# A change to a kernel

A Trainium2 kernel in Tile for eight cores. Each change is traced through the code before it is run; then its result is given, and at the end why.

## The inputs

From the reference program:

~~~python
kernel_name = 'mk_adaln_d2_jaxref_r8_197e6f'
~~~

The reference program's inputs, by name, type and shape, before any split over the cores:

~~~text
L0_attn_x: bfloat16 [16, 256, 128]
L0_attn_Wqkv: bfloat16 [128, 384]
L0_attn_bqkv: bfloat16 [384]
L0_attn_Wout: bfloat16 [128, 128]
L0_attn_bout: bfloat16 [128]
L0_attn_rel_emb: bfloat16 [511, 8]
L0_ffn_router_w: bfloat16 [128, 16]
L0_ffn_router_b: bfloat16 [16]
L0_ffn_gate_up_proj: bfloat16 [16, 128, 256]
L0_ffn_gate_up_bias: bfloat16 [16, 256]
L0_ffn_down_proj: bfloat16 [16, 128, 128]
L0_ffn_down_bias: bfloat16 [16, 128]
L0_c: bfloat16 [16, 128]
L0_wmod: bfloat16 [128, 768]
L1_attn_Wk: bfloat16 [128, 1024]
L1_attn_Wv: bfloat16 [128, 1024]
L1_attn_Wo: bfloat16 [1024, 128]
L1_attn_gate: bfloat16 [16, 2]
L1_attn_freqs: bfloat16 [16, 64]
L1_ffn_W_r: bfloat16 [128, 128]
L1_ffn_W_k: bfloat16 [128, 128]
L1_ffn_W_v: bfloat16 [128, 128]
L1_ffn_mu_r: bfloat16 [128]
L1_ffn_mu_k: bfloat16 [128]
L1_c: bfloat16 [16, 128]
L1_wmod: bfloat16 [128, 768]
~~~

## The kernel

This version passes the check below. Parts that the changes do not touch are left out, as marked.

~~~python
import math
import concourse.bass as bass
import concourse.tile as tile
from concourse import mybir
F = mybir.ActivationFunctionType
A = mybir.AluOpType
AX = mybir.AxisListType
dt = mybir.dt
F32, BF, HF, I32, I16 = dt.float32, dt.bfloat16, dt.float16, dt.int32, dt.int16
S8 = (("core_a", "core_b", "hbm"), None, None)
def input_shard_spec():
    return {
        "L0_attn_x": S8,
        "L0_c": S8[:2],
        "L1_c": S8[:2],
    }
MAGIC = 12582912.0
CPH = 10.0 / (2.0 * math.pi)
TWO_PI = 6.2831850
ALPHA = 1.702
SILU_CAP = (7.0 * ALPHA) / (1.0 + math.exp(-7.0 * ALPHA))
def bc(ap, shape):
    return ap.to_broadcast(shape)
def kernel(tc, ins, outs):
    nc = tc.nc
    V, G, S, T = nc.vector, nc.gpsimd, nc.scalar, nc.tensor
    out = outs[0]
    from contextlib import ExitStack
    with ExitStack() as es:
        es.enter_context(nc.allow_non_contiguous_dma(reason="small strided loads"))
        cp = es.enter_context(tc.sbuf_pool(name="const", bufs=1))
        wk = es.enter_context(tc.sbuf_pool(name="work", bufs=2))
        pm = es.enter_context(tc.psum_pool(name="pm", bufs=2))
        def cst(shape, d, name):
            return cp.tile(shape, d, name=name)
        def after(later, earlier):
            tc.add_manual_dep(
                later.ins, earlier.ins.name,
                mybir.DependencyInfo(mybir.DependencyClass.NoSync, mybir.DependencyReason.DATA),
                reason="activation table order",
            )
        def mid(shape, d=F32):
            return pm.tile(shape, d, name="m", tag="m")
# ... lines 44 to 88 left out
        for q in range(4):
            es_ = slice(q * 4, q * 4 + 4)
            ld(out=guw[:, es_, :], in_=ins["L0_ffn_gate_up_proj"][es_, :, :].rearrange("e h f -> h e f"))
            ld(out=dnw[:, es_, :], in_=ins["L0_ffn_down_proj"][es_, :, :].rearrange("e i h -> i e h"))
        ld(out=gbc[:], in_=ins["L1_attn_gate"].rearrange("h g -> (h g)").partition_broadcast(128))
        ld(out=wv1[:], in_=ins["L1_attn_Wv"][:, :])
        ld(out=wo1[:], in_=ins["L1_attn_Wo"].rearrange("(k p) m -> p k m", p=128))
        ld(out=wk1[:], in_=ins["L1_attn_Wk"][:, :])
        region = ExitStack()
        region.enter_context(tc.manual_schedule(engines={mybir.EngineType.PE, mybir.EngineType.DVE, mybir.EngineType.Activation, mybir.EngineType.Pool}))
        pa = region.enter_context(tc.psum_pool(name="pa", bufs=1))
        def bank(tag, shape=(128, 512), d=F32):
            return pa.tile(list(shape), d, name=tag, tag=tag, bufs=4 if tag == "t" else 2)
        def pre_s(shape, d=F32):
            return bank("s", shape, d)
        def pre_t(shape, d=F32):
            return bank("s", shape, d)
        dm = cst([128, 512], BF, "dm")
        idb = cst([128, 128], BF, "idb")
        idh = cst([128, 128], HF, "idh")
        idf = cst([128, 128], F32, "idf")
        mhalf = cst([128, 2], F32, "mhalf")
        sel = cst([128, 4, 32], BF, "sel")
        ones_row = cst([1, 128], BF, "ones_row")
        wqp = cst([128, 16, 32], BF, "wqp")
        wkp = cst([128, 16, 32], BF, "wkp")
        bqp = cst([1, 16, 32], BF, "bqp")
        bkp = cst([1, 16, 32], BF, "bkp")
        rt = cst([128, 512], BF, "rt")
        qpi = cst([128, 1], F32, "qpi")
        shift = cst([128, 1], F32, "shift")
        hm = cst([128, 4], HF, "hm")
        magic = cst([128, 1], F32, "magic")
        mpad = [cst([128, 2, 4, 32], HF, f"mpad{i}") for i in range(4)]
        vaug = cst([128, 4, 16, 9], HF, "vaug")
        sT = cst([128, 512], HF, "sT")
        pidx = cst([128, 1], I32, "pidx")
        qmi = cst([128, 1], I32, "qmi")
        qmask = cst([128, 1], F32, "qmask")
        def ident(t):
            G.affine_select(out=t[:], in_=t[:], pattern=[[-1, 128]], compare_op=A.not_equal, fill=1.0, base=0, channel_multiplier=1)
        V.memset(dm[:], 0.0)
        V.memset(idf[:], 0.0)
        ident(idf)
        V.memset(mhalf[:], -0.5)
        for t in (wqp, wkp, bqp, bkp):
            V.memset(t[:], 0.0)
        V.memset(bkp[:, :, 24:25], 1.0)
        V.memset(idb[:], 0.0)
        ident(idb)
        V.memset(sel[:], 0.0)
        for o in (8, 16):
            G.affine_select(out=sel[0:8], in_=sel[0:8], pattern=[[0, 4], [-1, 32]], compare_op=A.not_equal, fill=1.0, base=o, channel_multiplier=1)
        G.iota(out=pidx[:], pattern=[[0, 1]], base=0, channel_multiplier=1)
        V.memset(ones_row[:], 1.0)
        V.memset(rt[:], 0.0)
        V.tensor_scalar(qmi[:], pidx[:], 3, 3, A.logical_shift_right, A.bitwise_and)
        V.tensor_scalar(qmask[:], qmi[:], 2.0, -1.0, A.is_equal, A.mult)
        pw_ = mid([128, 512])
        def warm(n):
            for _ in range(n):
                T.matmul(pw_[:], dm[:, 0:128], dm[:], start=True, stop=True)
        def rsqrt(y, v):
            return G.tensor_tensor(y, v, mhalf[:], A.pow)
        modt = cst([128, 2, 6, 2], F32, "modt")
        modl = [modt[:, l] for l in range(2)]
        gcol = cst([128, 2, 2, 2], F32, "gcol")
        grow = cst([128, 2, 2, 2, 128], F32, "grow")
        scT3 = cst([128, 3, 4], BF, "scT3")
        gsg = cst([128, 2, 2, 2], F32, "gsg")
        gch = cst([128, 2, 2, 2], HF, "gch")
        def mod_mm(p, l, chs):
            for ch in chs:
                for k in range(3):
                    T.matmul(p[:, l, ch, :], wm[l][:, ch * 128 : ch * 128 + 128], scT3[:, k, 2 * l : 2 * l + 2], start=(k == 0), stop=(k == 2))
        def mod_first(p):
            V.tensor_copy(modt[:, 0, 0:2, :], p[:, 0, 0:2, :])
            V.tensor_scalar(modt[:, 0, 1, :], modt[:, 0, 1, :], 1.0, None, A.add)
        def mod_rest(p):
            V.tensor_copy(modt[:, 0, 2:6, :], p[:, 0, 2:6, :])
            V.tensor_copy(modt[:, 1], p[:, 1])
            raw = modt[:, :, 2::3, :]
            V.tensor_scalar(modt[:, 1, 1, :], modt[:, 1, 1, :], CPH, CPH, A.mult, A.add)
            V.tensor_scalar(gsg[:], raw, 0.0, 2.0, A.is_ge, A.mult)
            V.scalar_tensor_tensor(gcol[:], raw, -1.0, raw, A.mult, A.max)
            V.tensor_scalar(modt[:, :, 4, :], modt[:, :, 4, :], 1.0, None, A.add)
            V.tensor_scalar(gsg[:], gsg[:], -1.0, None, A.add)
            V.tensor_scalar(modt[:, 1, 0, :], modt[:, 1, 0, :], CPH, None, A.mult)
            V.scalar_tensor_tensor(gch[:], gcol[:], 0.25, gsg[:], A.max, A.mult)
        def gate_rows(l, alloc):
            p = alloc([128, 2, 2, 128])
            for w in range(2):
                for b in range(2):
                    T.matmul(p[:, w, b, :], bc(gch[:, l, w, b : b + 1], [128, 128]), idh[:], start=True, stop=True)
            V.tensor_copy(grow[:, l], p[:])
        def ln_tiles():
            mv = wk.tile([128, 2, 2], F32, name="mv", tag="mv")
            st = wk.tile([128, 2, 6], F32, name="st", tag="st")
            return mv, st
        def ln_bn(src, b, i, mv, st):
            V.bn_stats(st[:, i, :], src[:, 2 * b + i, :])
        def ln_ag(i, mv, st):
            V.bn_aggr(mv[:, i, :], st[:, i, :])
        def ln_rs(mv):
            ve = wk.tile([128, 2], F32, name="ve", tag="ve")
            V.tensor_scalar(ve[:], mv[:, :, 1], 1e-5, None, A.add)
            rs = wk.tile([128, 2], F32, name="rs", tag="rs")
            rsqrt(rs[:], ve[:])
            return mv, rs
        def ln_stats(src, b):
            mv, st = ln_tiles()
            for i in range(2):
                ln_bn(src, b, i, mv, st)
            for i in range(2):
                ln_ag(i, mv, st)
            return ln_rs(mv)
        def ln_norm(src, b, mv, rs):
            xn = wk.tile([128, 2, 128], F32, name="xn", tag="xn")
            for i in range(2):
                V.tensor_scalar(xn[:, i, :], src[:, 2 * b + i, :], mv[:, i, 0:1], rs[:, i : i + 1], A.subtract, A.mult)
            return xn
        def ln_T(xn, alloc):
            pt = alloc([128, 256])
            for i in range(2):
                T.transpose(pt[:, i * 128 : i * 128 + 128], xn[:, i, :], idf[:])
            return pt
        def ln_out(pt, hT, l, j, off, b):
            S.activation(
                hT[:, b, off : off + 256], pt[:], F.Identity,
                scale=modl[l][:, 3 * j + 1, b : b + 1], bias=modl[l][:, 3 * j, b : b + 1],
            )
        def layernorm(src, hT, l, j, off, b, alloc):
            ln_out(ln_T(ln_norm(src, b, *ln_stats(src, b)), alloc), hT, l, j, off, b)
        hT = cst([128, 2, 256], HF, "hT")
        hlo = cst([128, 2, 256], HF, "hlo")
        hlof = hlo[:].rearrange("p b t -> p (b t)")
        hTf = hT[:].rearrange("p b t -> p (b t)")
        scf = cst([4, 128], F32, "scf")
        scr = cst([128, 4], F32, "scr")
        bcol = cst([128, 8], F32, "bcol")
        bqm = cst([128, 4], F32, "bqm")
        S.activation(scf[:], cc[:], F.Silu)
        S.preload_act_table(F.Exp)
        warm(8)
        psc = pre_s([128, 4])
        T.transpose(psc[:], scf[:], idf[0:4, 0:4])
        warm(3)
# ... lines 236 to 250 left out
        r1 = ln_rs(t1_[0])
        pma = pre_s([128, 2, 6, 2])
        mod_mm(pma, 0, (0, 1))
        def slots(dst, src, idx, cp_):
            s = src.rearrange("p (h d) -> p h d", d=8)
            for k in idx:
                cp_(dst[:, :, 8 * k : 8 * k + 8], s)
        slots(bqp, bqk[:, 0:128], (0, 1, 2), G.tensor_copy)
        slots(bkp, bqk[:, 128:256], (0, 2), G.tensor_copy)
        slots(wqp, wqkv[:, 0:128], (0, 1, 2), S.copy)
        xn0 = ln_norm(xin, 0, *r0)
        pt0 = ln_T(xn0, pre_t)
        mod_first(pma)
        slots(wkp, wqkv[:, 128:256], (0, 2), V.tensor_copy)
        xn1 = ln_norm(xin, 1, *r1)
        pt1 = ln_T(xn1, pre_t)
        prel = pre_s([8, 256], BF)
        for t in range(2):
            T.transpose(prel[:, t * 128 : t * 128 + 128], rel[:, t, :], idb[:])
        pb = pre_t([128, 8])
        for g in range(4):
            gs = slice(4 * g, 4 * g + 4)
            T.matmul(pb[:, g : g + 1], bqp[:, gs, :], ones_row[:, 0:1], start=True, stop=True)
            T.matmul(pb[:, 4 + g : 5 + g], bkp[:, gs, :], ones_row[:, 0:1], start=True, stop=True)
        warm(3)
        hf = [wk.tile([128, 256], F32, name="hf", tag="hf") for _ in range(2)]
        for b, pt in enumerate((pt0, pt1)):
            S.activation(hf[b][:], pt[:], F.Identity, scale=modl[0][:, 1, b : b + 1], bias=modl[0][:, 0, b : b + 1])
        V.tensor_copy(rt[0:8, 1:256], prel[:, 0:255])
        V.tensor_copy(hT[:, 0, :], hf[0][:])
        V.tensor_copy(hT[:, 1, :], hf[1][:])
        V.tensor_copy(rt[0:8, 257:512], prel[:, 0:255])
        for b in range(2):
            V.tensor_tensor(hlo[:, b, :], hf[b][:], hT[:, b, :], A.subtract)
        V.tensor_copy(bcol[:], pb[:])
        V.tensor_scalar(bqm[:], bcol[:, 0:4], qmask[:], None, A.mult)
        for t in mpad:
            G.memset(t[:], 0.0)
        V.memset(idh[:], 0.0)
        ident(idh)
        G.memset(vaug[:, :, :, 8:9], 1.0)
        V.memset(sT[:], 0.0)
        V.memset(qpi[:], TWO_PI / 4.0)
        V.memset(magic[:], MAGIC)
        V.memset(shift[:], -60.0)
        G.memset(hm[:], 1.0)
        G.affine_select(out=hm[:], in_=hm[:], pattern=[[-32, 4]], compare_op=A.is_ge, fill=0.0, base=0, channel_multiplier=1)
        G.affine_select(out=hm[:], in_=hm[:], pattern=[[32, 4]], compare_op=A.is_ge, fill=0.0, base=31, channel_multiplier=-1)
        bvcf = cst([128, 1], F32, "bvcf")
        xr = cst([128, 4, 128], F32, "xr")
        tinc = cst([128, 128], BF, "tinc")
        tstr = cst([128, 128], BF, "tstr")
        onesm = cst([128, 128], BF, "onesm")
        ti = cst([128, 2], I32, "ti")
        tcol = cst([128, 2], F32, "tcol")
        tp1 = cst([128, 2], F32, "tp1")
        invs = cst([128, 2], F32, "invs")
        gpos = cst([128, 16], F32, "gpos")
        gass = cst([128, 16], F32, "gass")
        gb = cst([128, 16, 2], F32, "gb")
        dnb2 = cst([16, 128], BF, "dnb2")
        qT = cst([128, 4, 512], HF, "qT")
        kT = cst([128, 4, 512], HF, "kT")
        qA = cst([128, 4, 512], HF, "qA")
        kS = cst([128, 4, 2, 4, 64], HF, "kS")
        attnT = cst([128, 2, 256], HF, "attnT")
        x2 = cst([128, 4, 128], F32, "x2")
        scale = 1.0 / math.sqrt(8.0)
        rot = cst([128, 2, 2, 1024], HF, "rot")
        wvp = cst([128, 16, 64], HF, "wvp")
        wva = cst([128, 16, 64], HF, "wva")
        wog = cst([128, 2, 8, 128], HF, "wog")
        woutg = cst([128, 2, 128], HF, "woutg")
        boutg = cst([1, 2, 128], HF, "boutg")
        hT2 = cst([128, 2, 256], HF, "hT2")
        exps = []
        lg = cst([128, 4, 16], F32, "lg")
        m8 = cst([128, 4, 8], F32, "m8")
# ... lines 329 to 334 left out
        def router_a(b, alloc):
            bs = slice(2 * b, 2 * b + 2)
            pl = alloc([128, 2, 16])
            for i in range(2):
                T.matmul(pl[:, i, :], ones_row[:, 0:128], rb[:], start=True, stop=False)
                T.matmul(pl[:, i, :], hT2[:, b, i * 128 : i * 128 + 128], rw[:], start=False, stop=True)
            V.tensor_copy(lg[:, bs], pl[:])
            for i in range(2 * b, 2 * b + 2):
                V.max(m8[:, i, :], lg[:, i, :])
        def router_b(b):
            bs = slice(2 * b, 2 * b + 2)
            V.tensor_tensor(ldf[:, bs], lg[:, bs], bc(m8[:, bs, 0:1], [128, 2, 16]), A.subtract)
            if b == 0:
                exps.append(S.activation(le[:, bs], ldf[:, bs], F.Exp))
            else:
                V.tensor_scalar(ldf[:, bs], ldf[:, bs], -1.0, None, A.add)
                exps.append(S.activation(le[:, bs], ldf[:, bs], F.Silu))
                V.reciprocal(ldf[:, bs], ldf[:, bs])
                V.tensor_tensor(le[:, bs], le[:, bs], ldf[:, bs], A.mult)
                V.tensor_scalar(ldf[:, bs], le[:, bs], -1.0, 1.0, A.mult, A.add)
                V.reciprocal(ldf[:, bs], ldf[:, bs])
                V.tensor_tensor(le[:, bs], le[:, bs], ldf[:, bs], A.mult)
            V.tensor_tensor(msk[:, bs], lg[:, bs], bc(m8[:, bs, 3:4], [128, 2, 16]), A.is_ge)
        def router_c(b):
            bs = slice(2 * b, 2 * b + 2)
            V.tensor_tensor(le[:, bs], le[:, bs], msk[:, bs], A.mult)
            V.reduce_sum(ls[:, bs], le[:, bs], AX.X)
            V.tensor_scalar(ls[:, bs], ls[:, bs], ALPHA, None, A.mult)
            V.reciprocal(lr[:, bs, 0], ls[:, bs])
            V.tensor_tensor(sc[:, bs], le[:, bs], bc(lr[:, bs], [128, 2, 16]), A.mult)
        def router_d(b, alloc):
            p = alloc([16, 256], HF)
            for i in range(2):
                T.transpose(p[:, i * 128 : i * 128 + 128], sc[:, 2 * b + i, :], idh[:])
            V.tensor_copy(sT[0:16, b * 256 : b * 256 + 256], p[:])
        if True:
            def proj(g):
                gs = slice(4 * g, 4 * g + 4)
                pq = bank("s")
                T.matmul(pq[:], wqp[:, gs, :], hTf, start=True, stop=False)
                T.matmul(pq[:], wqp[:, gs, :], hlof, start=False, stop=True)
                pk = bank("s")
                T.matmul(pk[:], sel[:], rt[:], start=True, stop=False)
                T.matmul(pk[:], wkp[:, gs, :], hTf, start=False, stop=False)
                T.matmul(pk[:], wkp[:, gs, :], hlof, start=False, stop=True)
                qh = wk.tile([128, 512], HF, name="qh", tag="qh")
                if g == 0:
                    S.activation(qh[:], pq[:], F.Identity, scale=qmask[:], bias=bqm[:, g : g + 1])
                    V.scalar_tensor_tensor(qT[:, g, :], pq[:], bcol[:, g : g + 1], qh[:], A.add, A.add)
                    S.activation(kT[:, g, :], pk[:], F.Identity, bias=bcol[:, 4 + g : 5 + g])
                else:
                    V.tensor_scalar(qh[:], pq[:], qmask[:], bqm[:, g : g + 1], A.mult, A.add)
                    V.scalar_tensor_tensor(qT[:, g, :], pq[:], bcol[:, g : g + 1], qh[:], A.add, A.add)
                    V.tensor_scalar(kT[:, g, :], pk[:], bcol[:, 4 + g : 5 + g], None, A.add)
            def vproj(b):
                pv = pre_t([128, 2, 128])
                for i in range(2):
                    T.matmul(pv[:, i, :], hT[:, b, i * 128 : i * 128 + 128], wqkv[:, 256:384], start=True, stop=True)
                V.tensor_copy(vaug[:, 2 * b : 2 * b + 2, :, 0:8], pv[:].rearrange("p i (h d) -> p i h d", d=8))
            def sub(k):
                n, u = divmod(k, 4)
                b, g = divmod(n, 4)
                return n, u, b, g
            def ks(g, eng):
                eng.tensor_tensor(
                    kS[:, g], bc(kT[:, g, ::4].rearrange("p (b o j) -> p b o j", b=2, o=1), [128, 2, 4, 64]),
                    bc(hm[:].rearrange("p (a u o) -> p a u o", a=1, o=1), [128, 2, 4, 64]), A.mult,
                )
            def s_mm(n):
                b, g = divmod(n, 4)
                ps = bank("s", (128, 2, 4, 64))
                for i in range(2):
                    T.matmul(
                        ps[:, i].rearrange("p u j -> p (u j)"),
                        qT[:, g, b * 256 + i * 128 : b * 256 + i * 128 + 128],
                        kS[:, g, b].rearrange("p u j -> p (u j)"),
                        start=True, stop=True,
                    )
                V.tensor_reduce(mpad[n % 4][:, :, :, 24], ps[:], AX.X, A.max, negate=True)
            def t_mm(k):
                n, u, b, g = sub(k)
                r = 32 * u
                ps = bank("t")
                def mm(jt):
                    T.matmul(
                        ps[:, jt * 256 : jt * 256 + 256],
                        kT[r : r + 25, g, b * 256 + jt * 128 : b * 256 + jt * 128 + 128],
                        qA[r : r + 25, g, b * 256 : b * 256 + 256],
                        start=True, stop=True,
                    )
                def fin():
                    pt = wk.tile([128, 2, 256], BF, name="pt", tag="pt", bufs=4)
                    exps.append(S.activation(pt[:], ps[:].rearrange("p (j i) -> p j i", j=2), F.Exp, scale=scale, bias=shift[:]))
                    pts[k] = pt
                return mm, fin
            pts, pos = {}, {}
            def tr(n):
                b, g = divmod(n, 4)
                bs = slice(b * 256, b * 256 + 256)
                pm_ = mid([128, 256])
                for i in range(2):
                    T.matmul(pm_[:, i * 128 : i * 128 + 128], mpad[n % 4][:, i], idh[:], start=True, stop=True)
                V.tensor_tensor(qA[:, g, bs], qT[:, g, bs], pm_[:], A.add)
            def pv_mm(k):
                n, u, b, g = sub(k)
                if k % 16 == 0:
                    pos[b] = mid([128, 2, 16, 9])
                pt = pts.pop(k)
                for i in range(2):
                    for jt in range(2):
                        T.matmul(
                            pos[b][:, i, 4 * g + u, :],
                            pt[:, jt, i * 128 : i * 128 + 128],
                            vaug[:, 2 * b + jt, 4 * g + u, :],
                            start=(jt == 0), stop=(jt == 1),
                        )
            ans = {}
            def fin1(b):
                po = pos[b]
                rec = wk.tile([128, 2, 16, 1], F32, name="rec", tag="rec")
                V.reciprocal(rec[:], po[:, :, :, 8:9])
                an = wk.tile([128, 2, 16, 8], HF, name="an", tag="an")
                V.tensor_tensor(an[:], po[:, :, :, 0:8], bc(rec[:], [128, 2, 16, 8]), A.mult)
                ans[b] = an
            def fin2(b):
                pt2 = pre_t([128, 256], HF)
                for i in range(2):
                    T.transpose(pt2[:, i * 128 : i * 128 + 128], ans[b][:, i].rearrange("p h d -> p (h d)"), idh[:])
                S.activation(attnT[:, b, :], pt2[:], F.Identity, bias=bvcf[:])
            def fin3(b):
                pr = pre_t([128, 2, 128])
                for i in range(2):
                    T.matmul(pr[:, i, :], ones_row[:, 0:128], boutg[:, b, :], start=True, stop=False)
                    T.matmul(pr[:, i, :], attnT[:, b, i * 128 : i * 128 + 128], woutg[:, b, :], start=False, stop=True)
                x2i.append(V.tensor_tensor(x2[:, 2 * b : 2 * b + 2, :], xr[:, 2 * b : 2 * b + 2, :], pr[:], A.add))
                xns[b] = ln_stats(x2, b)
            xns = {}
            x2i = []
            def late0():
                G.iota(out=ti[:], pattern=[[128, 2]], base=0, channel_multiplier=1)
                V.tensor_scalar(tcol[:], ti[:], 1.0 / (2.0 * math.pi), None, A.mult)
                V.tensor_scalar(tp1[:], ti[:], 1.0, None, A.add)
            def rotor(i):
                if True:
                    ph_ = wk.tile([128, 1024], F32, name="ph", tag="t1", bufs=2)
                    rn = wk.tile([128, 1024], F32, name="rn", tag="t1", bufs=2)
                    G.tensor_scalar(ph_[:], fbc[:], tcol[:, i : i + 1], 0.0, A.mult, A.add)
                    G.tensor_scalar(rn[:], fbc[:], tcol[:, i : i + 1], MAGIC, A.mult, A.add)
                    G.tensor_scalar(rn[:], rn[:], 1.0, -MAGIC, A.mult, A.add)
                    G.tensor_tensor(rot[:, i, 1, :], ph_[:], rn[:], A.subtract)
            def late1():
                V.tensor_copy(bvcf[:], bvc[:])
                G.tensor_copy(xr[:], xin[:])
                G.memset(onesm[:], 1.0)
                G.affine_select(out=tinc[:], in_=onesm[:], pattern=[[1, 128]], compare_op=A.is_ge, fill=0.0, base=0, channel_multiplier=-1)
                G.affine_select(out=tstr[:], in_=onesm[:], pattern=[[1, 128]], compare_op=A.is_gt, fill=0.0, base=0, channel_multiplier=-1)
            def late2():
                g2 = gbc[:].rearrange("p (h g) -> p h g", g=2)
                V.tensor_scalar(gpos[:], g2[:, :, 0], 1.0 / CPH, None, A.mult)
                V.tensor_scalar(gass[:], g2[:, :, 1], 1.0 / CPH, None, A.mult)
                V.tensor_scalar(dnb2[:], dnb[:], ALPHA, None, A.mult)
                rsqrt(invs[:], tp1[:])
                wv3 = wv1[:].rearrange("p (h d) -> p h d", d=64)
                G.tensor_tensor(wvp[:], wv3, bc(gpos[:].unsqueeze(2), [128, 16, 64]), A.mult)
                G.tensor_tensor(wva[:], wv3, bc(gass[:].unsqueeze(2), [128, 16, 64]), A.mult)
            proj(0)
            pmb = mid([128, 2, 6, 2])
            mod_mm(pmb, 0, (2, 3, 4, 5))
            ks(0, V)
            s_mm(0)
            mod_mm(pmb, 1, range(6))
            tr(0)
            def extras(p):
                if p == 0:
                    proj(1)
                    ks(1, V)
                    vproj(0)
                    s_mm(1)
                    tr(1)
                    mod_rest(pmb)
                    late0()
                    rotor(0)
                if p == 1:
                    proj(2)
                    ks(2, G)
                if p == 2:
                    s_mm(2)
                    tr(2)
                if p == 3:
                    proj(3)
                    ks(3, G)
                if p == 4:
                    s_mm(3)
                    tr(3)
                if p in (6, 8, 10, 12):
                    s_mm(p // 2 + 1)
                    tr(p // 2 + 1)
                if p == 4:
                    late1()
                    gate_rows(0, pre_t)
                    for b in range(2):
                        G.tensor_tensor(woutg[:, b, :], wout[:], grow[:, 0, 0, b, :], A.mult)
                        G.tensor_tensor(boutg[:, b, :], bout[:], grow[0:1, 0, 0, b, :], A.mult)
                if p == 5:
                    vproj(1)
                if p == 6:
                    gate_rows(1, pre_t)
                    late2()
                if p == 7:
                    pg_ = pre_t([128, 2, 16], BF)
                    for i in range(2):
                        T.transpose(pg_[:, i, :], gub[:, i::2], idb[0:16, 0:16])
                    V.tensor_scalar(gb[:, :, 0], pg_[:, 0, :], ALPHA, None, A.mult)
                    V.tensor_scalar(gb[:, :, 1], pg_[:, 1, :], 1.0, None, A.add)
                if p == 9:
                    fin1(0)
                    fin2(0)
                if p == 10:
                    fin3(0)
                    rotor(1)
                if p == 11:
                    xns[0] = ln_norm(x2, 0, *xns[0])
                if p == 12:
                    ln_out(ln_T(xns[0], pre_t), hT2, 0, 1, 0, 0)
                if p == 13:
                    router_a(0, pre_t)
                    router_b(0)
                if p == 14:
                    router_c(0)
                    for b in range(2):
                        G.tensor_tensor(wog[:, b], wo1[:], bc(grow[:, 1, 0, b : b + 1, :], [128, 8, 128]), A.mult)
                if p == 15:
                    router_d(0, pre_t)
            for p in range(16):
                a, b_ = t_mm(2 * p), t_mm(2 * p + 1)
# ... lines 570 to 580 left out
            pv_mm(31)
            fin1(1)
            fin2(1)
            fin3(1)
# ... lines 585 to 591 left out
        NA = 8
        with ExitStack() as ph:
            pe_ = ph.enter_context(tc.psum_pool(name="pe", bufs=2, reuse_waits="tile"))
            aux = mid
            pacc = [mid([128, 2, 128])]
# ... lines 597 to 601 left out
            def acc0(b):
                for i in range(2):
                    T.matmul(pacc[b][:, i, :], sT[0:16, b * 256 + i * 128 : b * 256 + i * 128 + 128], dnb2[:], start=(i == 0), stop=False, skip_group_check=True)
            silus = []
            def expert(e, b0, b1, stop, first=False):
                w = 256 * (b1 - b0)
                cols = hT2[:, b0:b1, :].rearrange("p b t -> p (b t)")
                pg = pe_.tile([128, w], F32, name="pg", tag="g")
                T.matmul(pg[:], guw[:, e, 0::2], cols, start=True, stop=True)
                pu = pe_.tile([128, w], F32, name="pu", tag="u")
                T.matmul(pu[:], guw[:, e, 1::2], cols, start=True, stop=True)
                psb = pe_.tile([128, w], F32, name="psb", tag="b")
                T.matmul(psb[:], bc(idb[:, e : e + 1], [128, 128]), sT[:, b0 * 256 : b1 * 256], start=True, stop=True)
                sg = wk.tile([128, w], HF, name="sg", tag="sg", bufs=3)
                a_ = S.activation(sg[:], pg[:], F.Silu, scale=ALPHA, bias=gb[:, e, 0:1])
                after(a_, exps[-2])
                silus.append(a_)
                up = wk.tile([128, w], HF, name="up", tag="up", bufs=3)
                if e % 4 == 3:
                    V.tensor_scalar(up[:], pu[:], gb[:, e, 1:2], -6.0, A.add, A.max)
                    V.tensor_scalar(up[:], up[:], 8.0, None, A.min)
                else:
                    S.activation(up[:], pu[:], F.Identity, bias=gb[:, e, 1:2])
                    V.tensor_scalar(up[:], up[:], 8.0, -6.0, A.min, A.max)
                ss = wk.tile([128, w], HF, name="ss", tag="ss", bufs=3)
                V.scalar_tensor_tensor(ss[:], sg[:], SILU_CAP, psb[:], A.min, A.mult)
                ac = wk.tile([128, w], HF, name="ac", tag="ac", bufs=3)
                (V if e % 4 == 1 else G).tensor_tensor(ac[:], up[:], ss[:], A.mult)
                for b in range(b0, b1):
                    for i in range(2):
                        o = (b - b0) * 256 + i * 128
                        T.matmul(pacc[b][:, i, :], ac[:, o : o + 128], dnw[:, e, :], start=False, stop=stop, skip_group_check=True)
            def x3_out(b):
                bs = slice(2 * b, 2 * b + 2)
                V.tensor_tensor(x3[:, bs, :], pacc[b][:], bc(grow[:, 0, 1, b : b + 1, :], [128, 2, 128]), A.mult)
                V.tensor_tensor(x3[:, bs, :], x3[:, bs, :], x2[:, bs, :], A.add)
            acc0(0)
            for e in range(NA):
                expert(e, 0, 1, False)
            def dve_late(i_):
                after(i_, x2i[-1])
            for i in range(2):
                dve_late(V.tensor_scalar(rot[:, i, 0, :].bitcast(I16), rot[:, i, 1, :].bitcast(I16), 0x7FFF, None, A.bitwise_and))
                a_ = S.activation(rot[:, i, 0, :], rot[:, i, 0, :], F.Sin, scale=-TWO_PI, bias=qpi[:])
                after(a_, silus[-1])
                a_ = S.activation(rot[:, i, 1, :], rot[:, i, 1, :], F.Sin, scale=TWO_PI)
                after(a_, silus[-1])
            p = aux([128, 384], BF)
# ... lines 650 to 652 left out
            dve_late(V.tensor_copy(muf[:, 0, :], mu[:]))
            dve_late(V.tensor_scalar(muf[:, 1, :], mu[:], -1.0, 1.0, A.mult, A.add))
            for i in range(2):
                for k in range(2):
                    V.tensor_scalar(wmu[:, i, k, :], wT[:, i, :], muf[:, k, i : i + 1], None, A.mult)
            for b in range(2):
                V.scalar_tensor_tensor(wvg[:, b, :], wT[:, 2, :], 128.0, grow[:, 1, 1, b, :], A.mult, A.mult)
            G.memset(hT3[:, :, 256:257], 0.0)
            pacc.append(mid([128, 2, 128]))
            acc0(1)
            for e in range(NA, 16):
# ... lines 664 to 673 left out
        with ExitStack() as ph:
            pw = ph.enter_context(tc.psum_pool(name="pw", bufs=6, reuse_waits="tile"))
            def wide():
                return pw.tile([128, 512], F32, name="w", tag="w")
            U = {}
            def unit(j):
                return j // 4, (j // 2) % 2, slice((j % 2) * 512, (j % 2) * 512 + 512)
            def half(name, d=HF, bufs=2):
                return wk.tile([128, 512], d, name=name, tag=name, bufs=bufs)
            def cols(j, o=0):
                b, i, _ = unit(j)
                return hT3[:, b, i * 128 + o : i * 128 + o + 128]
            def k_mm(j):
                pk = wide()
                T.matmul(pk[:], cols(j), wk1[:, unit(j)[2]], start=True, stop=True)
                U[j] = {"pk": pk, "q": wk.tile([128, 4, 512], HF, name="q", tag="q", bufs=4)}
            def k_t1(j):
                t1 = half("t1", F32)
                S.activation(t1[:], U[j]["pk"][:], F.Identity, bias=magic[:])
                U[j]["t1"] = t1
            def k_fr(j):
                fr = half("frk")
                V.scalar_tensor_tensor(fr[:], U[j]["t1"][:], MAGIC, U[j]["pk"][:], A.subtract, A.subtract)
                U[j]["fr"] = fr
            def k_fa(j):
                fa = half("fa")
                V.tensor_scalar(fa[:].bitcast(I16), U[j]["fr"][:].bitcast(I16), 0x7FFF, None, A.bitwise_and)
                U[j]["fa"] = fa
            def vp_mm(j):
                p = wide()
                T.matmul(p[:], cols(j), wvpf[:, unit(j)[2]], start=True, stop=True)
                vp = half("vp")
                S.copy(vp[:], p[:])
                for k in range(2):
                    G.tensor_tensor(U[j]["q"][:, k, :], vp[:], rot[:, unit(j)[1], k, unit(j)[2]], A.mult)
            def va_mm(j):
                p = wide()
                T.matmul(p[:], cols(j, 1), wvaf[:, unit(j)[2]], start=True, stop=True)
                U[j]["va"] = half("va")
                U[j]["pva"] = p
            def va_ev(j):
                S.copy(U[j]["va"][:], U[j]["pva"][:])
            def k_sin(j):
                cs = half("cs1")
                S.activation(cs[:], U[j]["fr"][:], F.Sin, scale=TWO_PI)
                U[j]["cs1"] = cs
            def k_cos(j):
                cs = half("cs0")
                S.activation(cs[:], U[j]["fa"][:], F.Sin, scale=-TWO_PI, bias=qpi[:])
                U[j]["cs0"] = cs
            def qa(j, k):
                V.tensor_tensor(U[j]["q"][:, k, :], U[j]["va"][:], U[j]["cs%d" % (k - 2)][:], A.mult)
            def cum(j, k):
                pc = wide()
                tm = tinc if k < 2 else tstr
                carry = unit(j)[1] == 1
                if carry:
                    T.matmul(pc[:], onesm[:], U[j - 2]["q"][:, k, :], start=True, stop=False)
                T.matmul(pc[:], tm[:], U[j]["q"][:, k, :], start=not carry, stop=True)
                return pc
            def zmul(j, k, src):
                z = half("z%d" % k)
                m = rot[:, unit(j)[1], k, unit(j)[2]] if k < 2 else U[j]["cs%d" % (k - 2)][:]
                V.tensor_tensor(z[:], src[:], m, A.mult)
                U[j]["z%d" % k] = z
            def ysum(j):
                py = wide()
                for c in range(4):
                    for k in (3, 2, 0, 1):
                        T.matmul(py[:, c * 128 : c * 128 + 128], U[j]["z%d" % k][:, c * 128 : c * 128 + 128], idh[:], start=(k == 3), stop=(k == 1))
                U[j]["py"] = py
            def y_ev(j):
                yT = wk.tile([128, 4, 128], HF, name="yT", tag="yT", bufs=2)
                S.copy(yT[:].rearrange("p a b -> p (a b)"), U[j]["py"][:])
                U[j]["yT"] = yT
            pos4 = {}
            def yout(j):
                b, i, _ = unit(j)
                n, h = divmod(j, 2)
                if h == 0:
                    pos4[n] = mid([128, 128])
                po = pos4[n]
                for c in range(4):
                    T.matmul(po[:], U[j]["yT"][:, c, :], wog[:, b, 4 * h + c, :], start=(h == 0 and c == 0), stop=(h == 1 and c == 3))
                if h == 1:
                    V.scalar_tensor_tensor(x4[:, n, :], po[:], invs[:, i : i + 1], x3[:, n, :], A.mult, A.add)
# ... lines 760 to 762 left out
            def ffn(b):
# ... lines 764 to 766 left out
                rl = wk.tile([128, 256], HF, name="rl", tag="rl")
                S.activation(rl[:], pk[:], F.Relu, scale=1.0 / 16.0)
                ka = wk.tile([128, 256], HF, name="ka", tag="ka")
# ... lines 770 to 774 left out
                th = wk.tile([128, 2, 128], F32, name="th", tag="th")
# ... lines 776 to 779 left out
                o1 = wk.tile([128, 2, 128], F32, name="o1", tag="o1")
# ... lines 781 to 783 left out
            def gather(b):
                with tc.collective(replica_groups=[list(range(8))], shared_outs=[every[b][:]], sems=1) as col:
                    (recv,) = col.sems
                    col.remote_dma_broadcast_einops(every[b][:], mine[:, b].rearrange("p a c -> p (a c)"), remote_sem=recv, repeat="R p f -> S p R f")
                    col.wait_inc(recv, 16, acquire=[every[b][:]])
                for r in range(8):
                    (nc.sync if r % 2 == 0 or b == 0 else nc.scalar).dma_start(
                        out=out[2 * r + b, :, :].rearrange("(t p) c -> p t c", p=128),
                        in_=every[b][:, r, :].rearrange("p (a c) -> p a c", c=128),
                    )
            EN = mybir.EngineType
            with tc.manual_schedule(engines={EN.PE, EN.DVE, EN.Activation}):
# ... lines 796 to 810 left out
                N = 8
# ... lines 812 to 859 left out
~~~

## The check

Each version is built for the chip and then run in the instruction-level simulator with its race detector on. The run must end, and the outputs must be finite and agree with the reference within bounds. A version can fail by a data race, a semaphore race, a deadlock, NaN or inf, wrong values, a read of memory that it has not written, or a refusal by the build. The simulator fills memory that was never written with NaN and refuses most reads of bytes that still belong to an earlier tile. Tile gives a tile its slot at its first write; tiles of one tag take their slots in the order in which the code first writes them, while other ready work may be reordered; a deadlock over slots is found when the kernel is built.

## Change 1, to the kernel above

~~~diff
--- before.py
+++ after.py
@@ -98,7 +98,7 @@
         region.enter_context(tc.manual_schedule(engines={mybir.EngineType.PE, mybir.EngineType.DVE, mybir.EngineType.Activation, mybir.EngineType.Pool}))
         pa = region.enter_context(tc.psum_pool(name="pa", bufs=1))
         def bank(tag, shape=(128, 512), d=F32):
-            return pa.tile(list(shape), d, name=tag, tag=tag, bufs=4 if tag == "t" else 2)
+            return pa.tile(list(shape), d, name=tag, tag=tag, bufs=3)
         def pre_s(shape, d=F32):
             return bank("s", shape, d)
         def pre_t(shape, d=F32):
@@ -116,7 +116,6 @@
         bkp = cst([1, 16, 32], BF, "bkp")
         rt = cst([128, 512], BF, "rt")
         qpi = cst([128, 1], F32, "qpi")
-        shift = cst([128, 1], F32, "shift")
         hm = cst([128, 4], HF, "hm")
         magic = cst([128, 1], F32, "magic")
         mpad = [cst([128, 2, 4, 32], HF, f"mpad{i}") for i in range(4)]
@@ -134,6 +133,7 @@
         for t in (wqp, wkp, bqp, bkp):
             V.memset(t[:], 0.0)
         V.memset(bkp[:, :, 24:25], 1.0)
+        V.memset(bqp[:, :, 24:25], -60.0 * math.sqrt(8.0))
         V.memset(idb[:], 0.0)
         ident(idb)
         V.memset(sel[:], 0.0)
@@ -155,6 +155,7 @@
         gcol = cst([128, 2, 2, 2], F32, "gcol")
         grow = cst([128, 2, 2, 2, 128], F32, "grow")
         scT3 = cst([128, 3, 4], BF, "scT3")
+        mraw = cst([128, 2, 6, 2], F32, "mraw")
         gsg = cst([128, 2, 2, 2], F32, "gsg")
         gch = cst([128, 2, 2, 2], HF, "gch")
         def mod_mm(p, l, chs):
@@ -292,10 +293,9 @@
         V.memset(sT[:], 0.0)
         V.memset(qpi[:], TWO_PI / 4.0)
         V.memset(magic[:], MAGIC)
-        V.memset(shift[:], -60.0)
         G.memset(hm[:], 1.0)
         G.affine_select(out=hm[:], in_=hm[:], pattern=[[-32, 4]], compare_op=A.is_ge, fill=0.0, base=0, channel_multiplier=1)
-        G.affine_select(out=hm[:], in_=hm[:], pattern=[[32, 4]], compare_op=A.is_ge, fill=0.0, base=31, channel_multiplier=-1)
+        G.affine_select(out=hm[:], in_=hm[:], pattern=[[32, 4]], compare_op=A.is_ge, fill=0.0, base=23, channel_multiplier=-1)
         bvcf = cst([128, 1], F32, "bvcf")
         xr = cst([128, 4, 128], F32, "xr")
         tinc = cst([128, 128], BF, "tinc")
@@ -312,7 +312,7 @@
         qT = cst([128, 4, 512], HF, "qT")
         kT = cst([128, 4, 512], HF, "kT")
         qA = cst([128, 4, 512], HF, "qA")
-        kS = cst([128, 4, 2, 4, 64], HF, "kS")
+        kS = cst([128, 4, 4, 128], HF, "kS")
         attnT = cst([128, 2, 256], HF, "attnT")
         x2 = cst([128, 4, 128], F32, "x2")
         scale = 1.0 / math.sqrt(8.0)
@@ -368,49 +368,60 @@
                 T.transpose(p[:, i * 128 : i * 128 + 128], sc[:, 2 * b + i, :], idh[:])
             V.tensor_copy(sT[0:16, b * 256 : b * 256 + 256], p[:])
         if True:
-            def proj(g):
+            pqk = {}
+            def proj_mm(g, tag="s"):
                 gs = slice(4 * g, 4 * g + 4)
-                pq = bank("s")
-                T.matmul(pq[:], wqp[:, gs, :], hTf, start=True, stop=False)
-                T.matmul(pq[:], wqp[:, gs, :], hlof, start=False, stop=True)
-                pk = bank("s")
+                pk = bank(tag)
                 T.matmul(pk[:], sel[:], rt[:], start=True, stop=False)
                 T.matmul(pk[:], wkp[:, gs, :], hTf, start=False, stop=False)
                 T.matmul(pk[:], wkp[:, gs, :], hlof, start=False, stop=True)
+                pq = bank(tag)
+                T.matmul(pq[:], wqp[:, gs, :], hTf, start=True, stop=False)
+                T.matmul(pq[:], wqp[:, gs, :], hlof, start=False, stop=True)
+                pqk[g] = pq, pk
+            def proj_h(g):
+                pq, pk = pqk[g]
                 qh = wk.tile([128, 512], HF, name="qh", tag="qh")
-                if g == 0:
+                if g < 2:
                     S.activation(qh[:], pq[:], F.Identity, scale=qmask[:], bias=bqm[:, g : g + 1])
-                    V.scalar_tensor_tensor(qT[:, g, :], pq[:], bcol[:, g : g + 1], qh[:], A.add, A.add)
-                    S.activation(kT[:, g, :], pk[:], F.Identity, bias=bcol[:, 4 + g : 5 + g])
                 else:
                     V.tensor_scalar(qh[:], pq[:], qmask[:], bqm[:, g : g + 1], A.mult, A.add)
-                    V.scalar_tensor_tensor(qT[:, g, :], pq[:], bcol[:, g : g + 1], qh[:], A.add, A.add)
-                    V.tensor_scalar(kT[:, g, :], pk[:], bcol[:, 4 + g : 5 + g], None, A.add)
+                S.activation(kT[:, g, :], pk[:], F.Identity, bias=bcol[:, 4 + g : 5 + g])
+                pqk[g] += (qh,)
+            def proj_q(g):
+                pq, pk, qh = pqk[g]
+                V.scalar_tensor_tensor(qT[:, g, :], pq[:], bcol[:, g : g + 1], qh[:], A.add, A.add)
+            def ks(g):
+                m = bc(hm[:].unsqueeze(2), [128, 4, 128])
+                if g == 0:
+                    V.scalar_tensor_tensor(kS[:, g], bc(pqk[g][1][:, ::4].unsqueeze(1), [128, 4, 128]), bcol[:, 4 + g : 5 + g], m, A.add, A.mult)
+                else:
+                    G.tensor_tensor(kS[:, g], bc(kT[:, g, ::4].unsqueeze(1), [128, 4, 128]), m, A.mult)
             def vproj(b):
-                pv = pre_t([128, 2, 128])
+                pv = pre_s([128, 2, 128])
                 for i in range(2):
                     T.matmul(pv[:, i, :], hT[:, b, i * 128 : i * 128 + 128], wqkv[:, 256:384], start=True, stop=True)
-                V.tensor_copy(vaug[:, 2 * b : 2 * b + 2, :, 0:8], pv[:].rearrange("p i (h d) -> p i h d", d=8))
+                return pv
+            def vproj_ev(b, pv):
+                S.copy(vaug[:, 2 * b : 2 * b + 2, :, 0:8], pv[:].rearrange("p i (h d) -> p i h d", d=8))
             def sub(k):
                 n, u = divmod(k, 4)
                 b, g = divmod(n, 4)
                 return n, u, b, g
-            def ks(g, eng):
-                eng.tensor_tensor(
-                    kS[:, g], bc(kT[:, g, ::4].rearrange("p (b o j) -> p b o j", b=2, o=1), [128, 2, 4, 64]),
-                    bc(hm[:].rearrange("p (a u o) -> p a u o", a=1, o=1), [128, 2, 4, 64]), A.mult,
-                )
+            pss = {}
             def s_mm(n):
                 b, g = divmod(n, 4)
                 ps = bank("s", (128, 2, 4, 64))
                 for i in range(2):
                     T.matmul(
-                        ps[:, i].rearrange("p u j -> p (u j)"),
+                        ps[:, i],
                         qT[:, g, b * 256 + i * 128 : b * 256 + i * 128 + 128],
-                        kS[:, g, b].rearrange("p u j -> p (u j)"),
+                        kS[:, g, :, b * 64 : b * 64 + 64],
                         start=True, stop=True,
                     )
-                V.tensor_reduce(mpad[n % 4][:, :, :, 24], ps[:], AX.X, A.max, negate=True)
+                pss[n] = ps
+            def s_red(n):
+                V.tensor_reduce(mpad[n % 4][:, :, :, 24], pss[n][:], AX.X, A.max, negate=True)
             def t_mm(k):
                 n, u, b, g = sub(k)
                 r = 32 * u
@@ -424,7 +435,7 @@
                     )
                 def fin():
                     pt = wk.tile([128, 2, 256], BF, name="pt", tag="pt", bufs=4)
-                    exps.append(S.activation(pt[:], ps[:].rearrange("p (j i) -> p j i", j=2), F.Exp, scale=scale, bias=shift[:]))
+                    exps.append(S.activation(pt[:], ps[:].rearrange("p (j i) -> p j i", j=2), F.Exp, scale=scale))
                     pts[k] = pt
                 return mm, fin
             pts, pos = {}, {}
@@ -497,49 +508,52 @@
                 wv3 = wv1[:].rearrange("p (h d) -> p h d", d=64)
                 G.tensor_tensor(wvp[:], wv3, bc(gpos[:].unsqueeze(2), [128, 16, 64]), A.mult)
                 G.tensor_tensor(wva[:], wv3, bc(gass[:].unsqueeze(2), [128, 16, 64]), A.mult)
-            proj(0)
+            proj_mm(0)
+            proj_mm(1, "t")
+            ks(0)
+            proj_h(0)
+            proj_q(0)
             pmb = mid([128, 2, 6, 2])
             mod_mm(pmb, 0, (2, 3, 4, 5))
-            ks(0, V)
+            pv0 = vproj(0)
             s_mm(0)
             mod_mm(pmb, 1, range(6))
+            proj_h(1)
+            S.copy(mraw[:], pmb[:])
+            ks(1)
+            s_red(0)
+            proj_q(1)
             tr(0)
+            vproj_ev(0, pv0)
             def extras(p):
-                if p == 0:
-                    proj(1)
-                    ks(1, V)
-                    vproj(0)
-                    s_mm(1)
-                    tr(1)
-                    mod_rest(pmb)
+                if p in (0, 2):
+                    g = p // 2 + 2
+                    proj_mm(g)
+                    s_mm(g - 1)
+                    s_red(g - 1)
+                    proj_h(g)
+                    ks(g)
+                    proj_q(g)
+                if p == 9:
+                    fin1(0)
+                if p in (1, 3, 5, 7, 9, 11, 13):
+                    tr((p + 1) // 2)
+                if p in (4, 6, 8, 10, 12):
+                    s_mm(p // 2 + 1)
+                    s_red(p // 2 + 1)
+                if p == 4:
+                    mod_rest(mraw)
                     late0()
                     rotor(0)
-                if p == 1:
-                    proj(2)
-                    ks(2, G)
-                if p == 2:
-                    s_mm(2)
-                    tr(2)
-                if p == 3:
-                    proj(3)
-                    ks(3, G)
-                if p == 4:
-                    s_mm(3)
-                    tr(3)
-                if p in (6, 8, 10, 12):
-                    s_mm(p // 2 + 1)
-                    tr(p // 2 + 1)
-                if p == 4:
                     late1()
+                if p == 5:
+                    vproj_ev(1, vproj(1))
+                if p == 6:
                     gate_rows(0, pre_t)
                     for b in range(2):
                         G.tensor_tensor(woutg[:, b, :], wout[:], grow[:, 0, 0, b, :], A.mult)
                         G.tensor_tensor(boutg[:, b, :], bout[:], grow[0:1, 0, 0, b, :], A.mult)
-                if p == 5:
-                    vproj(1)
-                if p == 6:
                     gate_rows(1, pre_t)
-                    late2()
                 if p == 7:
                     pg_ = pre_t([128, 2, 16], BF)
                     for i in range(2):
@@ -547,10 +561,10 @@
                     V.tensor_scalar(gb[:, :, 0], pg_[:, 0, :], ALPHA, None, A.mult)
                     V.tensor_scalar(gb[:, :, 1], pg_[:, 1, :], 1.0, None, A.add)
                 if p == 9:
-                    fin1(0)
                     fin2(0)
                 if p == 10:
                     fin3(0)
+                    late2()
                     rotor(1)
                 if p == 11:
                     xns[0] = ln_norm(x2, 0, *xns[0])
~~~

### Trace

1. The hunks in order.
   - `bank` gives both tags `bufs=3`, where "s" had 2 and "t" had 4.
   - `shift` goes, with its memset and its use as the bias of `Exp`; column 24 of `bqp` gets `-60.0 * math.sqrt(8.0)`.
   - `mraw` [128, 2, 6, 2] F32 is new.
   - The second `affine_select` on `hm` has base 23, where it was 31.
   - `kS` becomes [128, 4, 4, 128].
   - `proj` splits into `proj_mm`, `proj_h` and `proj_q`; `ks`, `vproj` and `s_mm` change, and `s_red` and `vproj_ev` are split off.
   - The preamble before `extras` is reordered, and `S.copy(mraw[:], pmb[:])` is added.
   - The stages of `extras` move; `mod_rest` takes `mraw` at p = 4.

2. PSUM space. `pm` takes 2 banks. `pa` took 2 + 4 and now takes 3 + 3, so the total is 8 banks as before, and 8 exist. In SBUF `kS` keeps 4·4·128 = 2048 elements against 4·2·4·64 = 2048; `mraw` adds 96 bytes per partition and `shift` takes away 4. No space concern.

3. Does the shift survive the move into `bqp`? The slots copies write columns 0:24 of `bqp` only (k = 0, 1, 2), so column 24 keeps about -170 in bf16. The matmul into `pb` puts that in rows 32u+24 of `bcol[:, 0:4]`. `qmask` is -1 where (p>>3)&3 is 2; row 24 gives 3, so `bqm` and `qh` are zero there. `qT` row 24 is then 0 - 170 + 0. `bkp` column 24 is 1.0, so `kT` row 24 is 1. In `t_mm` rows r to r+24 include it, and the score gets -170, which times 1/sqrt(8) is about -60.1. The rounding is the same for all keys of a query, and the ratio `po[:, :, :, 0:8]` times `rec` cancels it.

4. Does that row spoil the maximum? `hm` now keeps 0 <= p - 32u <= 23. Row 24 is masked out of `kS`, and the maximum is over the true scores. `tr` adds the negated maximum to row 24 of `qA`, giving -170 - max. The sums agree with the earlier arithmetic.

5. Shapes. `kT[:, g, ::4]` has 128 columns, 64 per batch. `kS[:, g, :, b*64:b*64+64]` is [128, 4, 64], 256 columns, matching `ps[:, i]`. Two of them fill 512 fp32, one bank. `ks(0)` reads `pk` from PSUM as its only PSUM tensor, with `m` in SBUF, on VectorE; the Trainium skill allows one PSUM tensor input. For g ≥ 1 GpSimd reads `kT` and `hm`, both SBUF. `vproj_ev` and the copy to `mraw` run on ScalarE, which may read PSUM.

6. Slots of "s". In the preamble `pk0`, `pq0` and `pv0` take the three slots, and `s_mm(0)` needs one back. `pk0` is finished by `ks(0)` and `proj_h(0)`, and `pq0` by `proj_q(0)`; all three are written before `s_mm(0)` and depend on nothing later. At p = 0 `proj_mm(2)` takes two and `s_mm(1)` the third, after `s_red(0)` and `vproj_ev(0, pv0)` have freed theirs. At p = 2 the same happens with group 3. From p = 4 the tiles come and go one after another. No cycle shows.

7. Slots of "t". `proj_mm(1, "t")` takes two; `proj_h(1)` and `proj_q(1)` finish them in the preamble. Each trip then makes two tiles. The loop body that places `fin` is left out, so how many are live at once is not settled by the printed lines; nothing printed asks for four.

8. Order of `tr`. `tr(n)` runs at p = 2n-1 and scores for n start at p = 2n: `tr(1)` at 1 for p = 2, `tr(4)` at 7 for p = 8, `tr(7)` at 13 for p = 14. `s_red(n)` comes at p = 2n-2, one trip earlier. `proj_q(2)` at p = 0 precedes `s_mm(2)` at p = 2, and `proj_q(3)` at p = 2 precedes `s_mm(3)` at p = 4. At p = 9 `fin1(0)` is written before `tr(5)`, so `pos[0]` can give up its "m" slot even if `pos[1]` already has the other.

9. Moved gates. `mod_rest(mraw)` at p = 4 writes `gch` before `gate_rows(0, ...)` and `gate_rows(1, ...)` at p = 6. `late2` at p = 10 feeds `wvp`, `wva` and `invs`, whose printed uses lie in later phases. These close.

10. Who writes the bytes that `S.copy(mraw[:], pmb[:])` reads? The read covers l = 0, 1, ch = 0 to 5 and both columns: 24 fp32 per partition. The writers of `pmb` are `mod_mm(pmb, 0, (2, 3, 4, 5))`, which fills `pmb[:, 0, 2:6, :]`, 8 values, and `mod_mm(pmb, 1, range(6))`, which fills 12. That makes 20. The four of `pmb[:, 0, 0:2, :]` have no writer: chunks 0 and 1 of layer 0 went to another tile, `mod_mm(pma, 0, (0, 1))`, evacuated by `mod_first(pma)`.

11. Could a matmul fill those four as a side effect? By the Trainium skill's PSUM page a start matmul clears the written bits of its bank and not the data, and bytes outside its output keep what they had. So those bytes hold whatever the slot held: untouched memory, or the zeros of `pw_` if that slot was reused, which are bytes of an earlier tile. Neither is a write under `pmb`.

12. Did the older code read them? `mod_rest` copied `p[:, 0, 2:6, :]` and `p[:, 1]`, precisely the 20 written values. The new copy takes the whole tile. `mod_rest(mraw)` still leaves out `mraw[:, 0, 0:2, :]`, so a NaN there would not reach an output; the read itself is the event, and it happens on every schedule, ahead of the main loop.

13. Weighing. The shift, the mask, the slots and the order hold on the printed lines, with the "t" count open only through left-out lines. The whole-tile copy of `pmb` reads four values per partition that no instruction writes, whatever the schedule. The forecast is a refused or flagged read of unwritten memory at that copy; a report of NaN at the same instruction would be the next most likely form.

Verdict before the run: it reads memory that it has not written, or goes out of bounds (chance of passing: 10 in 100).

### Result

The version read memory that it had not written, or went out of bounds.

~~~text
concourse.bass_interp.WorkerFailure: Worker process crashed during simulation: 1 (exit code 1), 2 (exit code 1), 3 (exit code 1), 4 (exit code 1), 5 (exit code 1), 6 (exit code 1), 7 (exit code 1), 8 (exit code 1)
Worker 1 raised RuntimeError: Attempt to read data for psum tensor m_397 (id: 12) accessed memory that's partially uninitialized
(The other workers' errors are in this exception's `raised`, and on stderr.)
~~~

## Trying a fix

Steps 10 to 12 found it: the partially uninitialized psum tensor m_397 is `pmb`, an "m" tile, read whole by `S.copy(mraw[:], pmb[:])`. The repair must limit the copy to the 20 written values, the same ones that `mod_rest` takes from `mraw`.

~~~diff
--- before.py
+++ after.py
@@ -520,5 +520,6 @@
             mod_mm(pmb, 1, range(6))
             proj_h(1)
-            S.copy(mraw[:], pmb[:])
+            S.copy(mraw[:, 0, 2:6, :], pmb[:, 0, 2:6, :])
+            S.copy(mraw[:, 1], pmb[:, 1])
             ks(1)
             s_red(0)
~~~

The two copies read just what the two `mod_mm(pmb, ...)` calls write, and `mod_rest(mraw)` reads just what they fill, so no unwritten byte remains in this path. One more ScalarE instruction adds no tile and no wait in a circle. What the first stop may have hidden is everything after it: the values after the shift moved into `bqp`. They look sound on the printed lines. Chance of passing: 88 in 100.

The patched version passed the check.

The pass confirms that the two slice copies cure the fault: the patched version no longer reads the four unwritten values, and nothing reads `mraw[:, 0, 0:2, :]`. It was not run on a chip. The patch orders nothing further and gives up only the single whole-tile instruction. The shift, the mask, `bufs=3` and the moved stages passed together, and none was tested alone. No other printed place needs mending.

## Why change 1 failed

Here the check refuses the copy's read of memory that was never written, even though the values are later ignored; this comes from the check's text and the message. Before the change `mod_rest(pmb)` took only `p[:, 0, 2:6, :]` and `p[:, 1]`, which kept its reads to what the matmuls had written.

On a chip the copy would move four stale values into `mraw[:, 0, 0:2, :]`, and `mod_rest` never reads those, so the results would be unharmed (not run). The objection is the checker's.

The trace in hindsight. The deciding work is steps 10 to 12. Step 8 holds: its formulas for `tr(n)` and `s_red(n)` are right for n = 1 to 7, and `tr(0)` and `s_red(0)` stand in the preamble, before the loop. Step 7 left the "t" count open on lines left out of the loop; the patched version keeps `bufs=3` and passes, which settles it, and with it the shift, mask and slot order, as far as the check goes.

To carry over. When a copy of selected slices is replaced by one copy of a whole tile, compare the elements that any instruction has written under that tile's name with the elements the copy reads, even if later code ignores the rest.
